# A change to a kernel

A Trainium2 kernel in Tile for eight cores. Each change is traced through the code before it is run; then its result is given, and at the end why.

## The inputs

From the reference program:

~~~python
kernel_name = 'mk_flamingo_gated_d1_seqx_r4_51d8a4'
~~~

The reference program's inputs, by name, type and shape, before any split over the cores:

~~~text
x: bfloat16 [16, 256, 256]
ctx_1024: bfloat16 [16, 256, 256]
g_xattn: bfloat16 [1]
g_ffn: bfloat16 [1]
L0_xattn_Wq: bfloat16 [256, 256]
L0_xattn_bq: bfloat16 [256]
L0_xattn_Wk: bfloat16 [256, 256]
L0_xattn_bk: bfloat16 [256]
L0_xattn_Wv: bfloat16 [256, 256]
L0_xattn_bv: bfloat16 [256]
L0_ffn_router_kernel_DE: bfloat16 [256, 8]
L0_ffn_kernel_gating_EDF: bfloat16 [8, 256, 512]
L0_ffn_kernel_up_EDF: bfloat16 [8, 256, 512]
L0_ffn_kernel_down_EFD: bfloat16 [8, 512, 256]
~~~

## The kernel

This version passes the check below.

~~~python
import concourse.bass as bass
import concourse.tile as tile
from concourse import mybir
F32 = mybir.dt.float32
BF16 = mybir.dt.bfloat16
AF = mybir.ActivationFunctionType
OP = mybir.AluOpType
AX = mybir.AxisListType
PSUM = bass.MemoryType.PSUM
P = 128
D = 256
H = 16
HD = 16
E = 8
F = 512
C = 128
EPS = 1e-5
def input_shard_spec():
    ax = ("core_a", "core_b", "hbm")
    return {"x": (ax, None, None), "ctx_1024": (ax, None, None)}
def kernel(tc, ins, outs):
    nc = tc.nc
    x, ctx = ins["x"], ins["ctx_1024"]
    out = outs[0]
    from contextlib import ExitStack
    I32 = mybir.dt.int32
    U32 = mybir.dt.uint32
    F16 = mybir.dt.float16
    ET = mybir.EngineType
    with ExitStack() as st:
        const = st.enter_context(tc.tile_pool(name="const", bufs=1))
        wpool = st.enter_context(tc.tile_pool(name="wpool", bufs=1))
        act = st.enter_context(tc.tile_pool(name="act", bufs=1))
        work = st.enter_context(tc.tile_pool(name="work", bufs=2))
        ps_m = st.enter_context(tc.tile_pool(name="ps_m", bufs=2, space=PSUM))
        ps_x = tc.tile_pool(name="ps_x", bufs=1, space=PSUM)
        ps_xp = ps_x.__enter__()
        def ctile(pool, shape, dt, name):
            return pool.tile(shape, dt, name=name, tag=name)
        def wtile(shape, dt, name, bufs=2):
            return work.tile(shape, dt, name=name, tag=name, bufs=bufs)
        def psum_m(shape, dt):
            return ps_m.tile(shape, dt, name="pm", tag="m")
        xbank = [ps_xp.tile([P, 512], F32, name=f"xb{i}", tag=f"xb{i}") for i in range(6)]
        xt = ctile(act, [P, 2, 2, D], BF16, "xt")
        ct = ctile(act, [P, 2, 2, D], BF16, "ct")
        bqrow = ctile(const, [1, D], BF16, "bqrow")
        bkrow = ctile(const, [1, D], BF16, "bkrow")
        gt = ctile(const, [P, 2], BF16, "gt")
        bvb = ctile(const, [P, D], BF16, "bvb")
        wr = ctile(const, [P, 2, E], BF16, "wr")
        w_in = {n: ctile(wpool, [P, 2, D], BF16, "raw" + n) for n in ("Wk", "Wq", "Wv")}
        wqT = ctile(wpool, [P, 2, D], BF16, "wqT")
        wkT = ctile(wpool, [P, 2, D], BF16, "wkT")
        wvT = ctile(wpool, [P, 2, D], BF16, "wvT")
        ident = ctile(const, [P, P], BF16, "ident")
        mhalf = ctile(const, [P, 2], F32, "mhalf")
        va = ctile(act, [P, 2, 2, H, HD + 1], BF16, "va")
        tg = ctile(const, [P, 2], F32, "tg")
        dume = ctile(const, [P, 1], F32, "dume")
        warm = ctile(const, [P, 512], BF16, "warm")
        bqk = ctile(const, [P, 4], F32, "bqk")
        hmask = ctile(const, [P, 8], F32, "hmask")
        mb0 = ctile(const, [P, 1], F32, "mb0")
        qraw = ctile(act, [P, 2, 2, 2 * P], BF16, "qraw")
        cT = ctile(act, [P, 2, 4, P], BF16, "cT")
        xnT = ctile(act, [P, 2, 4, P], BF16, "xnT")
        qT = ctile(act, [P, 2, 8, 2, 2 * P], BF16, "qT")
        kT = ctile(act, [P, 2, 2, 2 * P], BF16, "kT")
        x1 = ctile(act, [P, 2, 2, D], F32, "x1")
        mine = ctile(act, [P, 2, 2, D], BF16, "mine")
        xb = ctile(act, [P, 2, 2, D], F32, "xb")
        tbv = ctile(const, [P, D], F32, "tbv")
        identf = ctile(const, [P, P], F32, "identf")
        onesf = ctile(const, [P, P], F32, "onesf")
        tri = ctile(const, [P, P], BF16, "tri")
        ones = ctile(const, [P, P], BF16, "ones")
        iotac = ctile(const, [P, C, E], BF16, "iotac")
        iota8 = ctile(const, [P, E], F32, "iota8")
        wrc = ctile(const, [P, 2, E], F32, "wrc")
        wrf = ctile(const, [P, 2, E], F32, "wrf")
        den = ctile(act, [P, 2, 2, 2, 8], F32, "den")
        okm = ctile(act, [P, 1], BF16, "okm")
        nraw = ctile(act, [1, 2, E], F32, "nraw")
        code = ctile(act, [1, 2], I32, "code")
        codef = ctile(act, [1, 16], F32, "codef")
        codes = ctile(act, [1, 8, 16], F32, "codes")
        gcode = ctile(act, [1, 1], I32, "gcode")
        V, A, T, G = nc.vector, nc.scalar, nc.tensor, nc.gpsimd
        MS = tc.manual_schedule(engines={ET.PE, ET.Activation, ET.DVE, ET.Pool, ET.SP})
        MS.__enter__()
        def ldw(eng, n):
            eng.dma_start(out=w_in[n][:], in_=ins["L0_xattn_" + n].rearrange("(k p) d -> p k d", p=P))
        def ldx(b):
            nc.sync.dma_start(out=xt[:, b], in_=x[b].rearrange("(p j) d -> p j d", j=2))
        def ldc(b):
            nc.sync.dma_start(out=ct[:, b], in_=ctx[b].rearrange("(p j) d -> p j d", j=2))
        V.memset(warm[:], 1.0)
        V.memset(dume[:], 0.0)
        ldx(0)
        ldw(A, "Wk")
        ldc(0)
        ldw(A, "Wq")
        G.memset(ident[:], 0.0)
        G.affine_select(out=ident[:], in_=ident[:], compare_op=OP.not_equal, fill=1.0, base=0,
                        pattern=[[-1, P]], channel_multiplier=1)
        G.memset(mhalf[:], -0.5)
        G.memset(hmask[:], 1.0)
        G.affine_select(out=hmask[:], in_=hmask[:], compare_op=OP.is_ge, fill=0.0, base=0,
                        pattern=[[-HD, 8]], channel_multiplier=1)
        G.affine_select(out=hmask[:], in_=hmask[:], compare_op=OP.is_ge, fill=0.0, base=HD - 1,
                        pattern=[[HD, 8]], channel_multiplier=-1)
        G.memset(va[:, :, :, :, HD:HD + 1], 1.0)
        G.tensor_copy(out=identf[:], in_=ident[:])
        G.memset(onesf[:], 1.0 / D)
        nc.sync.dma_start(out=bkrow[:], in_=ins["L0_xattn_bk"].rearrange("(o f) -> o f", o=1))
        nc.sync.dma_start(out=bqrow[:], in_=ins["L0_xattn_bq"].rearrange("(o f) -> o f", o=1))
        A.activation(dume[:], dume[:], AF.Exp)
        ldw(nc.sync, "Wv")
        nc.sync.dma_start(out=gt[:, 0:1], in_=ins["g_xattn"][:].partition_broadcast(P))
        ldx(1)
        nc.sync.dma_start(out=bvb[:], in_=ins["L0_xattn_bv"][:].partition_broadcast(P))
        ldc(1)
        nc.sync.dma_start(out=wr[:], in_=ins["L0_ffn_router_kernel_DE"].rearrange("(k p) e -> p k e", p=P))
        nc.sync.dma_start(out=gt[:, 1:2], in_=ins["g_ffn"][:].partition_broadcast(P))
        wg, wu, wd = [], [], []
        for e in range(E):
            g_ = ctile(wpool, [P, 2, F], BF16, f"wg{e}")
            u_ = ctile(wpool, [P, 2, F], BF16, f"wu{e}")
            d_ = ctile(wpool, [P, 4, D], BF16, f"wd{e}")
            nc.sync.dma_start(out=g_[:], in_=ins["L0_ffn_kernel_gating_EDF"][e].rearrange("(k p) f -> p k f", p=P))
            nc.sync.dma_start(out=u_[:], in_=ins["L0_ffn_kernel_up_EDF"][e].rearrange("(k p) f -> p k f", p=P))
            nc.sync.dma_start(out=d_[:], in_=ins["L0_ffn_kernel_down_EFD"][e].rearrange("(k p) d -> p k d", p=P))
            wg.append(g_)
            wu.append(u_)
            wd.append(d_)
        def vcopy(out, in_):
            V.tensor_copy(out=out, in_=in_)
        def acopy(out, in_):
            A.copy(out=out, in_=in_)
        def ln_stats(srcs, tagp):
            n = len(srcs)
            mv = wtile([P, n, 2], F32, "mv" + tagp)
            bs = wtile([P, n, 6], F32, "bs" + tagp)
            for i, s in enumerate(srcs):
                V.bn_stats(out=bs[:, i], in_=s)
            for i, s in enumerate(srcs):
                V.bn_aggr(out=mv[:, i, :], in_=bs[:, i])
            ve = wtile([P, n], F32, "ve" + tagp)
            V.tensor_scalar(out=ve[:], in0=mv[:, :, 1], scalar1=EPS, scalar2=None, op0=OP.add)
            rs = wtile([P, n], F32, "rs" + tagp)
            G.tensor_tensor(out=rs[:], in0=ve[:], in1=mhalf[:, 0:n], op=OP.pow)
            return mv, rs
        def ln_apply(dst, srcs, mv, rs, eng=None):
            for j, s in enumerate(srcs):
                (eng or V).tensor_scalar(out=dst[:, j], in0=s, scalar1=mv[:, j, 0:1], scalar2=rs[:, j:j + 1],
                                op0=OP.subtract, op1=OP.mult)
        def w_transposes(n, dst, ev):
            pt = psum_m([P, 2, D], BF16)
            for dk in range(2):
                for ek in range(2):
                    T.transpose(out=pt[:, dk, ek * P:(ek + 1) * P], in_=w_in[n][:, ek, dk * P:(dk + 1) * P],
                                identity=ident[:])
            ev(out=dst[:], in_=pt[:])
        def xpose(src, b, dst, ev):
            pt = psum_m([P, 2, 2, P], BF16)
            for j in range(2):
                for dk in range(2):
                    T.transpose(out=pt[:, dk, j], in_=src[:, j, dk * P:(dk + 1) * P], identity=ident[:])
            ev(out=dst[:, :, 2 * b:2 * b + 2], in_=pt[:])
        def wq_of(dk, g):
            return wqT[:, dk, g * P:(g + 1) * P]
        def wk_of(dk, g):
            return wkT[:, dk, g * P:(g + 1) * P]
        def proj(b, dst, w_of, src, alloc, g0, ng, engs):
            pp = alloc([P, ng, 2 * P], F32)
            for gg in range(ng):
                for dk in range(2):
                    T.matmul(pp[:, gg], lhsT=w_of(dk, g0 + gg), rhs=src[:, dk, 2 * b:2 * b + 2].rearrange("p j t -> p (j t)"),
                             start=(dk == 0), stop=(dk == 1))
            raw = qraw if dst is qT else kT
            for gg in range(len(engs)):
                g = g0 + gg
                c = g if dst is qT else 2 + g
                bias = bqk[:, c:c + 1]
                if engs[gg] == "v":
                    V.tensor_scalar(out=raw[:, b, g], in0=pp[:, gg], scalar1=bias, scalar2=None, op0=OP.add)
                else:
                    A.activation(raw[:, b, g], pp[:, gg], AF.Identity, bias=bias)
            return pp
        def qmask(b, vs, g=None, eng=None):
            for v in vs:
                gs = slice(0, 2) if g is None else g
                (eng or V).tensor_scalar(out=qT[:, b, v, gs], in0=qraw[:, b, gs], scalar1=hmask[:, v:v + 1],
                                         scalar2=None, op0=OP.mult)
        def vproj(b):
            pv = psum_m([P, 2, D], F32)
            for j in range(2):
                for dk in range(2):
                    T.matmul(pv[:, j], lhsT=cT[:, dk, 2 * b + j], rhs=wvT[:, dk], start=(dk == 0), stop=(dk == 1))
            o, i_ = va[:, b, :, :, 0:HD], pv[:].rearrange("p j (h i) -> p j h i", h=H)
            if b == 0:
                V.tensor_scalar(out=o, in0=i_, scalar1=tg[:, 0:1], scalar2=None, op0=OP.mult)
            else:
                A.activation(o, i_, AF.Copy, scale=tg[:, 0:1])
        for i in range(5):
            T.matmul(xbank[4][:], lhsT=warm[:, 0:P], rhs=warm[:], start=True, stop=True)
        def xtile(i, bf):
            t = xbank[i]
            return lambda shape, dt: t[:].rearrange("p (g t) -> p g t", g=2)[:, 0:shape[1]]
        mv0, rs0 = ln_stats([xt[:, 0, j] for j in range(2)], "1")
        G.memset(tri[:], 1.0)
        G.affine_select(out=tri[:], in_=tri[:], compare_op=OP.is_gt, fill=0.0, base=0,
                        pattern=[[1, P]], channel_multiplier=-1)
        G.affine_select(out=tri[:], in_=tri[:], compare_op=OP.not_equal, fill=512.0, base=0,
                        pattern=[[-1, P]], channel_multiplier=1)
        G.memset(ones[:], 1.0)
        G.iota(iotac[:], pattern=[[1, C], [0, E]], base=0, channel_multiplier=0, allow_small_or_imprecise_dtypes=True)
        G.iota(iota8[:], pattern=[[1, E]], base=0, channel_multiplier=0, allow_small_or_imprecise_dtypes=True)
        w_transposes("Wk", wkT, vcopy)
        xpose(ct[:, 0], 0, cT, acopy)
        w_transposes("Wq", wqT, acopy)
        pb = psum_m([P, 4, 2], BF16)
        for g in range(4):
            T.transpose(out=pb[:, g, 0:1], in_=(bqrow, bkrow)[g // 2][:, (g % 2) * P:(g % 2 + 1) * P],
                        identity=ident[0:1, 0:1])
        xn0 = wtile([P, 2, D], BF16, "xn")
        ln_apply(xn0, [xt[:, 0, j] for j in range(2)], mv0, rs0)
        vcopy(out=bqk[:], in_=pb[:, :, 0])
        V.tensor_tensor(out=mb0[:], in0=bqk[:, 0:1], in1=hmask[:, 0:1], op=OP.mult)
        proj(0, kT, wk_of, cT, xtile(2, 0), 0, 2, "aa")
        xpose(xn0, 0, xnT, vcopy)
        w_transposes("Wv", wvT, acopy)
        pq = proj(0, qT, wq_of, xnT, xtile(0, 0), 0, 1, "")
        pr_ = proj(0, qT, wq_of, xnT, xtile(3, 0), 0, 1, "")
        A.activation(qT[:, 0, 0, 0], pq[:, 0], AF.Identity, scale=hmask[:, 0:1], bias=mb0[:, 0:1])
        V.tensor_scalar(out=qT[:, 0, 1, 0], in0=pr_[:, 0], scalar1=bqk[:, 0:1], scalar2=hmask[:, 1:2],
                        op0=OP.add, op1=OP.mult)
        A.activation(qraw[:, 0, 0], pq[:, 0], AF.Identity, bias=bqk[:, 0:1])
        proj(0, qT, wq_of, xnT, xtile(1, 0), 1, 1, "v")
        qmask(0, range(2, 4), 0)
        A.activation(tg[:, 0:1], gt[:, 0:1], AF.Tanh)
        ps_x.__exit__(None, None, None)
        ps_o = st.enter_context(tc.tile_pool(name="ps_o", bufs=1, space=PSUM, reuse_waits="tile"))
        ps_s = tc.tile_pool(name="ps_s", bufs=2, space=PSUM, reuse_waits="tile")
        ps_sp = ps_s.__enter__()
        def psum_s(shape, dt=F32):
            return ps_sp.tile(shape, dt, name="sc", tag="sc")
        def psum_o(i):
            return ps_o.tile([P, 512], F32, name=f"po{i}", tag=f"po{i}")
        mv1 = {}
        po = {}
        def scores(b, hp):
            G_, v2 = divmod(hp, 4)
            sc = psum_s([P, 2, 2, 2 * P])
            for i in range(2):
                for kt in range(2):
                    T.matmul(sc[:, i, kt], lhsT=kT[:, b, G_, kt * P:(kt + 1) * P], rhs=qT[:, b, 2 * v2 + i, G_],
                             start=True, stop=True)
            pr = wtile([P, 2, 2, 2 * P], BF16, "pr", 6)
            A.activation(pr[:], sc[:], AF.Exp, scale=0.25)
            return pr
        def po_view(b, G_):
            if (b, G_) not in po:
                po[b, G_] = psum_o(G_)
            return po[b, G_][:, 0:2 * 8 * (HD + 1)].rearrange("p (j h i) -> p j h i", j=2, h=8)
        def av(b, hp, pr):
            G_, v2 = divmod(hp, 4)
            pov = po_view(b, G_)
            for i in range(2):
                h = 8 * G_ + 2 * v2 + i
                for j in range(2):
                    for kt in range(2):
                        T.matmul(pov[:, j, h % 8], lhsT=pr[:, i, kt, j * P:(j + 1) * P], rhs=va[:, b, kt, h],
                                 start=(kt == 0), stop=(kt == 1))
        def attn_out(b, G_):
            pov = po_view(b, G_)
            rl = wtile([P, 2, 8], F32, "rl")
            V.reciprocal(out=rl[:], in_=pov[:, :, :, HD])
            at = wtile([P, 2, 8, HD], F32, "at")
            V.tensor_tensor(out=at[:], in0=pov[:, :, :, 0:HD],
                            in1=rl[:].unsqueeze(3).to_broadcast([P, 2, 8, HD]), op=OP.mult)
            d0 = 8 * HD * G_
            V.tensor_tensor(out=x1[:, b, :, d0:d0 + 8 * HD], in0=at[:].rearrange("p j h i -> p j (h i)"),
                            in1=xb[:, b, :, d0:d0 + 8 * HD], op=OP.add)
            V.tensor_copy(out=den[:, b, G_], in_=pov[:, :, :, HD])
        def range_check():
            cl = wtile([P, 4 * H], F32, "cl")
            dv = den[:].rearrange("p b g j h -> p (b g j h)")
            V.tensor_scalar(out=cl[:], in0=dv, scalar1=1e-25, scalar2=1e25, op0=OP.max, op1=OP.min)
            V.tensor_tensor(out=cl[:], in0=cl[:], in1=dv, op=OP.is_equal)
            V.tensor_reduce(out=okm[:], in_=cl[:], axis=AX.X, op=OP.min)
        def flags():
            pk = psum_m([P, 1], F32)
            T.matmul(pk[:], lhsT=ones[:], rhs=okm[:], start=True, stop=True)
            f2 = wtile([1, 1], F32, "f2")
            nm = wtile([1, 2], F32, "nm")
            V.tensor_scalar(out=f2[:], in0=pk[0:1, :], scalar1=P - 0.5, scalar2=2.0, op0=OP.is_lt, op1=OP.mult)
            V.tensor_reduce(out=nm[:], in_=nraw[:], axis=AX.X, op=OP.max)
            V.tensor_scalar(out=code[:], in0=nm[:], scalar1=C + 0.5, scalar2=f2[:, 0:1], op0=OP.is_gt, op1=OP.add)
            V.tensor_reduce(out=codef[:], in_=code[:].unsqueeze(1).to_broadcast([1, 16, 2]), axis=AX.X, op=OP.max)
        def share_flags():
            cc.remote_dma_broadcast_einops(codes[:], codef[:], remote_sem=cc.sems[3], repeat="R p f -> S p R f")
        def any_flag():
            cc.wait_inc(cc.sems[3], 16, acquire=[codes[:]])
            V.tensor_reduce(out=gcode[:], in_=codes[:].rearrange("p r f -> p (r f)"), axis=AX.X, op=OP.max)
        def route_steps(b, big):
            R = {}
            def s0():
                ptf = psum_m([P, 2, 2, P], F32)
                for j in range(2):
                    for dk in range(2):
                        T.transpose(out=ptf[:, dk, j], in_=x1[:, b, j, dk * P:(dk + 1) * P], identity=identf[:])
                x1T = wtile([P, 2, 2, P], F32, "x1T")
                big(out=x1T[:], in_=ptf[:])
                R["x1T"] = x1T
                R["mv"], R["rs"] = ln_stats([x1[:, b, j] for j in range(2)], "2")
            def s1():
                pl = psum_m([P, 2, E], F32)
                for j in range(2):
                    for dk in range(2):
                        T.matmul(pl[:, j], lhsT=R["x1T"][:, dk, j], rhs=wrc[:, dk], start=(dk == 0), stop=(dk == 1))
                lg = wtile([P, 2, E], F32, "lg")
                vcopy(out=lg[:], in_=pl[:])
                mx = wtile([P, 2, 8], F32, "mx")
                ix = wtile([P, 2, 8], U32, "ix")
                for j in range(2):
                    V.max(out=mx[:, j], in_=lg[:, j])
                for j in range(2):
                    V.max_index(out=ix[:, j], in_max=mx[:, j], in_values=lg[:, j])
                ixf = wtile([P, 2, 2], F32, "ixf")
                vcopy(out=ixf[:], in_=ix[:, :, 0:2])
                E12 = wtile([P, 2, 2, E], F32, "E12")
                V.tensor_tensor(out=E12[:].rearrange("p j k e -> p (j k) e"),
                                in0=iota8[:].unsqueeze(1).to_broadcast([P, 4, E]),
                                in1=ixf[:].rearrange("p j k -> p (j k)").unsqueeze(2).to_broadcast([P, 4, E]),
                                op=OP.is_equal)
                m2 = wtile([P, 2, E], BF16, "m2")
                V.tensor_tensor(out=m2[:], in0=E12[:, :, 0], in1=E12[:, :, 1], op=OP.add)
                hi = wtile([P, 2, D], BF16, "hi", 4)
                ln_apply(hi, [x1[:, b, j] for j in range(2)], R["mv"], R["rs"], G)
                zz = wtile([P, 2, 8], F32, "zz")
                G.tensor_tensor(out=zz[:], in0=mx[:], in1=mx[:, :, 0:1].to_broadcast([P, 2, 8]), op=OP.subtract)
                G.tensor_tensor(out=zz[:], in0=zz[:], in1=R["rs"][:].unsqueeze(2).to_broadcast([P, 2, 8]), op=OP.mult)
                R.update(m2=m2, E12=E12, hi=hi, zz=zz)
            def s2():
                m2 = R["m2"]
                pp = psum_m([P, 3, E], F32)
                T.matmul(pp[:, 0], lhsT=tri[:], rhs=m2[:, 0], start=True, stop=True)
                T.matmul(pp[:, 1], lhsT=ones[:], rhs=m2[:, 0], start=True, stop=False)
                T.matmul(pp[:, 1], lhsT=tri[:], rhs=m2[:, 1], start=False, stop=True)
                for j in range(2):
                    T.matmul(pp[:, 2], lhsT=ones[:], rhs=m2[:, j], start=(j == 0), stop=(j == 1))
                pos = wtile([P, 2, E], BF16, "pos")
                V.tensor_scalar(out=pos[:], in0=pp[:, 0:2], scalar1=-512.0, scalar2=None, op0=OP.add)
                nn = wtile([1, E], I32, "nn")
                V.tensor_copy(out=nraw[:, b], in_=pp[0:1, 2])
                V.tensor_scalar(out=nn[:], in0=pp[0:1, 2], scalar1=1.0, scalar2=float(C), op0=OP.max, op1=OP.min)
                S = wtile([P, 2, C, E], BF16, "S")
                for j in range(2):
                    V.tensor_tensor(out=S[:, j], in0=iotac[:], in1=pos[:, j].unsqueeze(1).to_broadcast([P, C, E]),
                                    op=OP.is_equal)
                R.update(pos=pos, nn=nn, S=S)
            def s3():
                tz = wtile([P, 2, 8], F32, "tz")
                A.activation(tz[:], R["zz"][:], AF.Tanh, scale=0.5)
                dn = wtile([P, 2, 8], F32, "dn")
                V.tensor_scalar(out=dn[:], in0=tz[:], scalar1=-1.0, scalar2=1.0, op0=OP.mult, op1=OP.add)
                V.reciprocal(out=dn[:], in_=dn[:])
                es = wtile([P, 2, 8], F32, "es")
                V.scalar_tensor_tensor(out=es[:], in0=tz[:], scalar=1.0, in1=dn[:], op0=OP.add, op1=OP.mult)
                p1 = wtile([P, 2], F32, "p1")
                V.tensor_reduce(out=p1[:], in_=es[:], axis=AX.X, op=OP.add)
                V.reciprocal(out=p1[:], in_=p1[:])
                dd = wtile([P, 2], F32, "dd")
                V.scalar_tensor_tensor(out=dd[:], in0=es[:, :, 1], scalar=-1.0, in1=p1[:], op0=OP.add, op1=OP.mult)
                R["dd"] = dd
            def s4():
                th = wtile([P, 2], F32, "th")
                A.activation(th[:], R["dd"][:], AF.Tanh, scale=-0.5)
                w12 = wtile([P, 2, 2], F32, "w12")
                G.tensor_scalar(out=w12[:, :, 0], in0=th[:], scalar1=0.5, scalar2=0.5, op0=OP.mult, op1=OP.add)
                G.tensor_scalar(out=w12[:, :, 1], in0=th[:], scalar1=-0.5, scalar2=0.5, op0=OP.mult, op1=OP.add)
                wa = wtile([P, 2, 2, E], F32, "wa")
                G.tensor_tensor(out=wa[:].rearrange("p j k e -> p (j k) e"),
                                in0=R["E12"][:].rearrange("p j k e -> p (j k) e"),
                                in1=w12[:].rearrange("p j k -> p (j k)").unsqueeze(2).to_broadcast([P, 4, E]),
                                op=OP.mult)
                wt = wtile([P, 2, E], BF16, "wt", 4)
                G.tensor_tensor(out=wt[:], in0=wa[:, :, 0], in1=wa[:, :, 1], op=OP.add)
                R["wt"] = wt
            return R, [s0, s1, s2, s3, s4]
        def gather(R, eg, evs):
            if eg == 0:
                R["xg"] = wtile([P, 2, E, C], BF16, "xg")
            for m in range(2):
                pg = psum_m([P, 4, C], F32)
                for j in range(2):
                    T.matmul(pg[:], lhsT=R["hi"][:, j, m * P:(m + 1) * P],
                             rhs=R["S"][:, j, :, 4 * eg:4 * eg + 4].rearrange("p c e -> p e c"),
                             start=(j == 0), stop=(j == 1))
                evs[m](out=R["xg"][:, m, 4 * eg:4 * eg + 4], in_=pg[:])
        def slot_weights(R):
            pw = psum_m([P, E], F32)
            for e in range(E):
                for j in range(2):
                    T.matmul(pw[:, e:e + 1], lhsT=R["S"][:, j, :, e], rhs=R["wt"][:, j, e:e + 1],
                             start=(j == 0), stop=(j == 1))
            R["wsl"] = wtile([P, E], F32, "wsl")
            vcopy(out=R["wsl"][:], in_=pw[:])
        def scat_t(R, eg, ev):
            if eg == 0:
                R["ST"] = wtile([P, E, 2, P], BF16, "ST")
            pt = psum_m([P, 4, 2, P], BF16)
            for ei in range(4):
                for j in range(2):
                    T.transpose(out=pt[:, ei, j], in_=R["S"][:, j, :, 4 * eg + ei], identity=ident[:])
            ev(out=R["ST"][:, 4 * eg:4 * eg + 4], in_=pt[:])
        def load_counts(b, R):
            _, regs = nc.values_load_multi_w_load_instructions(
                R["nn"][0:1, 0:E], engines=[ET.PE], min_val=1, max_val=C,
                skip_runtime_bounds_check_because="clamped to [1, C] where it is computed")
            sh = [T.shape_register(8 * b + e) for e in range(E)]
            for q in range(2):
                T.move_shape(sh[4 * q:4 * q + 4], [[(1, regs[4 * q + i])] for i in range(4)])
            R["sh"] = sh
        def ffn_in(R, e):
            pgu = fbank[e % 2]
            for gu, w in ((0, wg), (1, wu)):
                for f in range(4):
                    for dk in range(2):
                        o, r = pgu[gu][:, f], R["xg"][:, dk, e]
                        o, r = o.shape_from_register(R["sh"][e]), r.shape_from_register(R["sh"][e])
                        T.matmul(o, lhsT=w[e][:, dk, f * P:(f + 1) * P], rhs=r, start=(dk == 0), stop=(dk == 1))
            sg = wtile([P, 4, C], BF16, "sg", 3)
            A.activation(sg[:], pgu[0][:], AF.Silu)
            hT = wtile([P, 4, C], BF16, "hT", 4)
            V.tensor_tensor(out=hT[:], in0=pgu[1][:], in1=sg[:], op=OP.mult)
            return hT
        def ffn_out(R, e, hT):
            if e == 0:
                R["ys"] = wtile([P, E, D], BF16, "ys")
            py = psum_m([P, D], F32)
            for f in range(4):
                T.matmul(py[:], lhsT=hT[:, f], rhs=wd[e][:, f], start=(f == 0), stop=(f == 3))
            A.activation(R["ys"][:, e], py[:], AF.Copy, scale=R["wsl"][:, e:e + 1])
        def scatter(R, e):
            if e == 0:
                R["pf"] = [psum_o(0), psum_o(1)]
            for j in range(2):
                T.matmul(R["pf"][j][:, 0:D], lhsT=R["ST"][:, e, j], rhs=R["ys"][:, e], start=(e == 0), stop=(e == E - 1))
        def finish(b, R):
            for j in range(2):
                V.scalar_tensor_tensor(out=mine[:, b, j], in0=R["pf"][j][:, 0:D], scalar=tg[:, 1:2], in1=x1[:, b, j],
                                       op0=OP.mult, op1=OP.add)
        def stage_weights(e):
            g_, u_, d_ = wtile([P, 2, F], BF16, "sw_g", 1), wtile([P, 2, F], BF16, "sw_u", 1), wtile([P, 4, D], BF16, "sw_d", 1)
            one = bass.ds(e, 1)
            nc.sync.dma_start(out=g_[:], in_=ins["L0_ffn_kernel_gating_EDF"][one].rearrange("o (k p) f -> p (o k) f", p=P))
            nc.sync.dma_start(out=u_[:], in_=ins["L0_ffn_kernel_up_EDF"][one].rearrange("o (k p) f -> p (o k) f", p=P))
            nc.sync.dma_start(out=d_[:], in_=ins["L0_ffn_kernel_down_EFD"][one].rearrange("o (k p) d -> p (o k) d", p=P))
            return g_, u_, d_
        def swiglu(ws, xin, k):
            pgu = fbank[k]
            for gu in range(2):
                for f in range(4):
                    for dk in range(2):
                        T.matmul(pgu[gu][:, f], lhsT=ws[gu][:, dk, f * P:(f + 1) * P], rhs=xin[:, dk],
                                 start=(dk == 0), stop=(dk == 1))
            sg = wtile([P, 4, C], BF16, "sgr", 1)
            A.activation(sg[:], pgu[0][:], AF.Silu)
            hT = wtile([P, 4, C], BF16, "hTr", 1)
            V.tensor_tensor(out=hT[:], in0=pgu[1][:], in1=sg[:], op=OP.mult)
            py = psum_m([P, D], F32)
            for f in range(4):
                T.matmul(py[:], lhsT=hT[:, f], rhs=ws[2][:, f], start=(f == 0), stop=(f == 3))
            return py
        def overflow(b, R):
            mxn = wtile([1, 8], F32, "mxn")
            mxi = wtile([1, 8], U32, "mxi")
            V.max(out=mxn[:], in_=nraw[:, b])
            V.max_index(out=mxi[:], in_max=mxn[:], in_values=nraw[:, b])
            ni = wtile([1, 8], I32, "ni")
            V.tensor_copy(out=ni[:], in_=mxn[:])
            ei = wtile([1, 8], I32, "ei")
            V.tensor_copy(out=ei[:], in_=mxi[:])
            for k in range(3):
                n = nc.values_load(ni[0:1, k:k + 1], min_val=0, max_val=2 * P,
                                   skip_runtime_bounds_check_because="counts of 256 tokens")
                with tc.If(n > C):
                    e = nc.values_load(ei[0:1, k:k + 1], min_val=0, max_val=E - 1,
                                       skip_runtime_bounds_check_because="index of one of E values")
                    ws = stage_weights(e)
                    pc = wtile([P, 2], F32, "pc")
                    wc = wtile([P, 2], BF16, "wc")
                    V.tensor_scalar(out=pc[:], in0=R["pos"][:, :, bass.ds(e, 1)].rearrange("p j o -> p (j o)"),
                                    scalar1=-float(C), scalar2=None, op0=OP.add)
                    V.tensor_copy(out=wc[:], in_=R["wt"][:, :, bass.ds(e, 1)].rearrange("p j o -> p (j o)"))
                    S2 = wtile([P, 2, C], BF16, "S2")
                    ST2 = wtile([P, 2, P], BF16, "ST2")
                    xg2 = wtile([P, 2, C], BF16, "xg2")
                    for j in range(2):
                        V.tensor_scalar(out=S2[:, j], in0=iotac[:, :, 0], scalar1=pc[:, j:j + 1], scalar2=None,
                                        op0=OP.is_equal)
                    pg = psum_m([P, 2, C], F32)
                    for m in range(2):
                        for j in range(2):
                            T.matmul(pg[:, m], lhsT=R["hi"][:, j, m * P:(m + 1) * P], rhs=S2[:, j],
                                     start=(j == 0), stop=(j == 1))
                    acopy(out=xg2[:], in_=pg[:])
                    pw = psum_m([P, 1], F32)
                    for j in range(2):
                        T.matmul(pw[:], lhsT=S2[:, j], rhs=wc[:, j:j + 1], start=(j == 0), stop=(j == 1))
                    ws2 = wtile([P, 1], F32, "ws2")
                    vcopy(out=ws2[:], in_=pw[:])
                    pt = psum_m([P, 2, P], BF16)
                    for j in range(2):
                        T.transpose(out=pt[:, j], in_=S2[:, j], identity=ident[:])
                    vcopy(out=ST2[:], in_=pt[:])
                    py = swiglu(ws, xg2, 0)
                    ys2 = wtile([P, D], BF16, "ys2")
                    A.activation(ys2[:], py[:], AF.Copy, scale=ws2[:, 0:1])
                    pa = psum_m([P, 2, D], F32)
                    for j in range(2):
                        T.matmul(pa[:, j], lhsT=ST2[:, j], rhs=ys2[:], start=True, stop=True)
                    for j in range(2):
                        V.scalar_tensor_tensor(out=mine[:, b, j], in0=pa[:, j], scalar=tg[:, 1:2], in1=mine[:, b, j],
                                               op0=OP.mult, op1=OP.add)
        def safe_attention():
            qv, kv = qT[:].rearrange("p b v g t -> p (b v g) t"), kT[:].rearrange("p b g t -> p (b g) t")
            vv = va[:].rearrange("p b kt h i -> p kt b h i")
            with tc.For_i(0, 2, 1) as b:
                with tc.For_i(0, 8, 1) as v:
                    for G_ in range(2):
                        qc, kc = wtile([P, 2 * P], BF16, "qc"), wtile([P, 2 * P], BF16, "kc")
                        vcopy(out=qc[:], in_=qv[:, bass.ds(b * 16 + v * 2 + G_, 1)].rearrange("p o t -> p (o t)"))
                        vcopy(out=kc[:], in_=kv[:, bass.ds(b * 2 + G_, 1)].rearrange("p o t -> p (o t)"))
                        hd = v + 8 * G_
                        for j in range(2):
                            ps = psum_m([P, 2 * P], F32)
                            T.matmul(ps[:], lhsT=qc[:, j * P:(j + 1) * P], rhs=kc[:], start=True, stop=True)
                            nm = wtile([P, 1], F32, "rnm")
                            V.tensor_reduce(out=nm[:], in_=ps[:], axis=AX.X, op=OP.max)
                            V.tensor_scalar(out=nm[:], in0=nm[:], scalar1=-0.25, scalar2=None, op0=OP.mult)
                            ex = wtile([P, 2, P], BF16, "rex")
                            A.activation(ex[:], ps[:].rearrange("p (k t) -> p k t", k=2), AF.Exp, scale=0.25,
                                         bias=nm[:, 0:1])
                            pt = psum_m([P, 2, P], BF16)
                            for kt in range(2):
                                T.transpose(out=pt[:, kt], in_=ex[:, kt], identity=ident[:])
                            pT = wtile([P, 2, P], BF16, "rpT")
                            vcopy(out=pT[:], in_=pt[:])
                            pv = psum_m([P, HD + 1], F32)
                            for kt in range(2):
                                T.matmul(pv[:], lhsT=pT[:, kt],
                                         rhs=vv[:, kt, bass.ds(b, 1), bass.ds(hd, 1)].rearrange("p o q i -> p (o q i)"),
                                         start=(kt == 0), stop=(kt == 1))
                            rl = wtile([P, 1], F32, "rrl")
                            V.reciprocal(out=rl[:], in_=pv[:, HD:HD + 1])
                            xo = x1[:, bass.ds(b, 1), j, bass.ds(hd * HD, HD)].rearrange("p o i -> p (o i)")
                            xi = xb[:, bass.ds(b, 1), j, bass.ds(hd * HD, HD)].rearrange("p o i -> p (o i)")
                            V.scalar_tensor_tensor(out=xo, in0=pv[:, 0:HD], scalar=rl[:, 0:1], in1=xi,
                                                   op0=OP.mult, op1=OP.add)
        def dense_experts(b):
            hiT = wtile([P, 2, 2, P], BF16, "hiT", 1)
            wts = wtile([P, 2, E], F32, "wts", 1)
            acc = wtile([P, 2, D], F32, "acc", 1)
            R, rs_ = route_steps(b, vcopy)
            rs_[0]()
            rs_[1]()
            rs_[3]()
            rs_[4]()
            vcopy(out=wts[:], in_=R["wt"][:])
            for j in range(2):
                pt = psum_m([P, 2, P], BF16)
                for dk in range(2):
                    T.transpose(out=pt[:, dk], in_=R["hi"][:, j, dk * P:(dk + 1) * P], identity=ident[:])
                vcopy(out=hiT[:, j], in_=pt[:])
            V.memset(acc[:], 0.0)
            with tc.For_i(0, E, 1) as e:
                ws = stage_weights(e)
                we = wtile([P, 2], F32, "we")
                vcopy(out=we[:], in_=wts[:, :, bass.ds(e, 1)].rearrange("p j o -> p (j o)"))
                for j in range(2):
                    py = swiglu(ws, hiT[:, j], j)
                    V.scalar_tensor_tensor(out=acc[:, j], in0=py[:], scalar=we[:, j:j + 1], in1=acc[:, j],
                                           op0=OP.mult, op1=OP.add)
            for j in range(2):
                V.scalar_tensor_tensor(out=mine[:, b, j], in0=acc[:, j], scalar=tg[:, 1:2], in1=x1[:, b, j],
                                       op0=OP.mult, op1=OP.add)
        def load_code(at):
            return nc.values_load(at, min_val=0, max_val=3,
                                  skip_runtime_bounds_check_because="a sum of 2 * (0 or 1) and 0 or 1")
        def rare(b, R):
            cv = load_code(code[0:1, b:b + 1])
            with tc.If(cv > 0):
                with tc.If(cv < 2) as cmp:
                    overflow(b, R)
                with cmp.Else():
                    if b == 0:
                        safe_attention()
                    dense_experts(b)
        from concourse.libnrt import ArmIdentity
        from concourse.kernels.custom_comms.operand import get_peer_info
        pa_of = {}
        for q in range(128):
            a = ArmIdentity(q, n=128)
            pa_of[a.logical] = a.pa
        every = ctile(act, [P, 2, 8, 2, D], BF16, "every")
        ov = out.rearrange("(r b) (p j) d -> b p r j d", b=2, j=2)
        def send(b, parts, cc, sems, enter):
            for arm in tc.SwitchCoreId(engines=[ET.Pool, ET.SP], n=128):
                rank = arm.logical % 8
                base = arm.logical - rank
                if rank:
                    info = get_peer_info(arm.pa, pa_of[base])
                    for sem, js in zip(sems, parts):
                        cc.remote_dma(every[:, b, rank, js], mine[:, b, js],
                                      remote_sem=sem, pid=info.peer_pid, routing_id=info.peer_routing_id,
                                      dma_engine_mask=info.peer_dma_mask)
                else:
                    if enter:
                        cc.wait_entry_barrier(synchronizes=[])
                    nc.sync.dma_start(out=ov[b][:, 0], in_=mine[:, b])
                    total = sum(bin(get_peer_info(pa_of[base + r], arm.pa).peer_dma_mask).count("1")
                                for r in range(1, 8))
                    for sem, js in zip(sems, parts):
                        cc.wait_inc(sem, total, acquire=[every[:, b, 1:8, js]])
                        nc.sync.dma_start(out=ov[b][:, 1:8, js], in_=every[:, b, 1:8, js])
        def b1_stats():
            mv1["s"] = ln_stats([xt[:, 1, j] for j in range(2)], "1")
        def b1_xn():
            mv1["xn"] = wtile([P, 2, D], BF16, "xn")
            ln_apply(mv1["xn"], [xt[:, 1, j] for j in range(2)], *mv1["s"])
        def xb_prep():
            G.tensor_scalar(out=tbv[:], in0=bvb[:], scalar1=tg[:, 0:1], scalar2=None, op0=OP.mult)
            for b in range(2):
                for j in range(2):
                    G.tensor_tensor(out=xb[:, b, j], in0=xt[:, b, j], in1=tbv[:], op=OP.add)
            G.tensor_copy(out=wrf[:], in_=wr[:])
        def router_centre():
            pwm = psum_m([P, E], F32)
            for dk in range(2):
                T.matmul(pwm[:], lhsT=onesf[:], rhs=wrf[:, dk], start=(dk == 0), stop=(dk == 1))
            V.tensor_tensor(out=wrc[:], in0=wrf[:], in1=pwm[:].unsqueeze(1).to_broadcast([P, 2, E]), op=OP.subtract)
        R0, r0 = route_steps(0, vcopy)
        R1, r1 = route_steps(1, acopy)
        def p1(dst, w_of, src, engs):
            return lambda: proj(1, dst, w_of, src, psum_m, 0, 2, engs)
        def dummy(b, G_, n=1):
            def f():
                for _ in range(n):
                    po_view(b, G_)
                    T.matmul(po[b, G_][:, 272:512], lhsT=warm[:, 0:P], rhs=warm[:, 0:240], start=True, stop=True)
            return f
        fill = {
            0: [lambda: qmask(0, range(4, 8), 0), lambda: qmask(0, range(4, 8), 1, G), lambda: vproj(0), b1_stats],
            1: [lambda: xpose(ct[:, 1], 1, cT, acopy), xb_prep, lambda: qmask(0, range(0, 2), 1), b1_xn,
                lambda: qmask(0, range(2, 4), 1)],
            3: [lambda: xpose(mv1["xn"], 1, xnT, vcopy)],
            4: [p1(kT, wk_of, cT, "av"), dummy(0, 0, 1)],
            5: [p1(qT, wq_of, xnT, "aa"), lambda: attn_out(0, 0)],
            6: [lambda: vproj(1), lambda: qmask(1, range(4, 8), 1, G), lambda: qmask(1, range(0, 4))],
            7: [lambda: qmask(1, range(4, 8), 0), router_centre],
            8: [lambda: attn_out(0, 1), dummy(1, 0, 1)],
            9: [dummy(1, 0, 1)],
            10: [r0[0]],
            11: [r0[1]],
            12: [dummy(1, 0, 2)],
            13: [r0[2], lambda: attn_out(1, 0)],
            14: [lambda: load_counts(0, R0)],
            15: [lambda: gather(R0, 0, (vcopy, acopy)), r0[3]],
        }
        avs = {2: (0, 1), 3: (2,), 4: (3,), 5: (4,), 6: (5,), 7: (6,), 8: (7,), 9: (8,), 10: (9,), 11: (10,), 12: (11,), 13: (12,), 14: (13,)}
        prs = {}
        N = 16
        prs[0] = scores(0, 0)
        for p in range(N):
            if p + 1 < N:
                prs[p + 1] = scores((p + 1) // 8, (p + 1) % 8)
            for q in avs.get(p, ()):
                av(q // 8, q % 8, prs.pop(q))
            for f in fill.get(p, ()):
                f()
        av(1, 6, prs.pop(14))
        av(1, 7, prs.pop(15))
        A.activation(dume[:], dume[:], AF.Silu)
        r0[4]()
        attn_out(1, 1)
        ps_s.__exit__(None, None, None)
        ps_f = st.enter_context(tc.tile_pool(name="ps_f", bufs=1, space=PSUM, reuse_waits="tile"))
        fbank = [[ps_f.tile([P, 4, C], F32, name=f"f{i}{k}", tag=f"f{i}{k}") for k in range(2)] for i in range(2)]
        for fb in fbank:
            for f_ in fb:
                T.matmul(f_[:], lhsT=warm[:, 0:P], rhs=warm[:], start=True, stop=True)
        A.activation(tg[:, 1:2], gt[:, 1:2], AF.Tanh)
        RR = (R0, R1)
        mfill = {
            0: [lambda: gather(R0, 1, (vcopy, acopy))],
            1: [lambda: scat_t(R0, 0, vcopy), lambda: slot_weights(R0)],
            2: [r1[0], range_check],
            3: [r1[1], lambda: scat_t(R0, 1, acopy)],
            4: [r1[2]],
            5: [flags],
            6: [lambda: load_counts(1, R1), lambda: gather(R1, 0, (acopy, vcopy)), r1[3]],
            7: [lambda: gather(R1, 1, (acopy, vcopy)), r1[4]],
            8: [lambda: slot_weights(R1), lambda: scat_t(R1, 0, vcopy)],
            9: [lambda: scat_t(R1, 1, acopy)],
        }
        sfill = {11: (), 12: (8, 9)}
        hs = {}
        for s in range(2 * E + 3):
            if s == 6:
                cm = tc.collective(replica_groups=[list(range(8))], shared_outs=[every[:], codes[:]], sems=4)
                cc = cm.__enter__()
                share_flags()
            if s == 12:
                any_flag()
            if s == 15:
                gv = load_code(gcode[0:1, 0:1])
            if s < 2 * E:
                hs[s] = ffn_in(RR[s // E], s % E)
            for f in mfill.get(s, ()):
                f()
            if 0 <= s - 2 < 2 * E:
                ffn_out(RR[(s - 2) // E], (s - 2) % E, hs.pop(s - 2))
            for q in sfill.get(s, (s - 3,) if s >= 3 else ()):
                scatter(RR[q // E], q % E)
                if q == E - 1:
                    finish(0, R0)
                    MS.__exit__(None, None, None)
                    send(0, [slice(0, 2)], cc, cc.sems[0:1], True)
                    MS = tc.manual_schedule(engines={ET.PE, ET.Activation, ET.DVE, ET.Pool, ET.SP})
                    MS.__enter__()
        finish(1, R1)
        MS.__exit__(None, None, None)
        send(1, [slice(0, 1), slice(1, 2)], cc, cc.sems[1:3], True)
        cm.__exit__(None, None, None)
        with tc.If(gv > 0, preferred_fallthrough_block=False):
            rare(0, R0)
            rare(1, R1)
            with tc.collective(replica_groups=[list(range(8))], shared_outs=[every[:]], sems=2) as cc:
                for b in range(2):
                    send(b, [slice(0, 2)], cc, cc.sems[b:b + 1], b == 0)
~~~

## The check

Each version is built for the chip and then run in the instruction-level simulator with its race detector on. The run must end, and the outputs must be finite and agree with the reference within bounds. A version can fail by a data race, a semaphore race, a deadlock, NaN or inf, wrong values, a read of memory that it has not written, or a refusal by the build. The simulator fills memory that was never written with NaN and refuses most reads of bytes that still belong to an earlier tile. Tile gives a tile its slot at its first write; tiles of one tag take their slots in the order in which the code first writes them, while other ready work may be reordered; a deadlock over slots is found when the kernel is built. The race detector takes semaphore waits and drains, with what follows from them, as order. Queue order serves between TensorE's matmuls and transposes, except in the row-tile case below; on another engine it does not order a compute instruction's write after an earlier compute instruction's read, whatever the distance. It also counts as data races, when nothing orders them, two engines on one PSUM bank and 32-partition quadrant, reads included; two matmuls from different row tiles of one tiling mode into one bank and quadrant; and two Pool instructions in which different Q7 cores both read or both write the same 16 partitions, the cores being counted from each operand's start partition. A wait on an engine's compute instruction covers its earlier compute instructions. Most reads of SBUF or PSUM bytes last written under another tensor's name are refused, padding included.

## Change 1, to the kernel above

~~~diff
--- before.py
+++ after.py
@@ -305,7 +305,7 @@
             cc.wait_inc(cc.sems[3], 16, acquire=[codes[:]])
             V.tensor_reduce(out=gcode[:], in_=codes[:].rearrange("p r f -> p (r f)"), axis=AX.X, op=OP.max)
         def route_steps(b, big):
-            R = {}
+            R = {"b": b}
             def s0():
                 ptf = psum_m([P, 2, 2, P], F32)
                 for j in range(2):
@@ -395,19 +395,16 @@
                 R["xg"] = wtile([P, 2, E, C], BF16, "xg")
             for m in range(2):
                 pg = psum_m([P, 4, C], F32)
-                for j in range(2):
-                    T.matmul(pg[:], lhsT=R["hi"][:, j, m * P:(m + 1) * P],
-                             rhs=R["S"][:, j, :, 4 * eg:4 * eg + 4].rearrange("p c e -> p e c"),
-                             start=(j == 0), stop=(j == 1))
+                for ei in range(4):
+                    e = 4 * eg + ei
+                    for j in range(2):
+                        T.matmul(pg[:, ei].shape_from_register(R["sh"][e]), lhsT=R["hi"][:, j, m * P:(m + 1) * P],
+                                 rhs=R["S"][:, j, :, e].shape_from_register(R["sg"][e]),
+                                 start=(j == 0), stop=(j == 1))
                 evs[m](out=R["xg"][:, m, 4 * eg:4 * eg + 4], in_=pg[:])
-        def slot_weights(R):
-            pw = psum_m([P, E], F32)
-            for e in range(E):
-                for j in range(2):
-                    T.matmul(pw[:, e:e + 1], lhsT=R["S"][:, j, :, e], rhs=R["wt"][:, j, e:e + 1],
-                             start=(j == 0), stop=(j == 1))
-            R["wsl"] = wtile([P, E], F32, "wsl")
-            vcopy(out=R["wsl"][:], in_=pw[:])
+        def weigh(R, j):
+            V.tensor_tensor(out=R["S"][:, j], in0=R["S"][:, j],
+                            in1=R["wt"][:, j].unsqueeze(1).to_broadcast([P, C, E]), op=OP.mult)
         def scat_t(R, eg, ev):
             if eg == 0:
                 R["ST"] = wtile([P, E, 2, P], BF16, "ST")
@@ -423,7 +420,10 @@
             sh = [T.shape_register(8 * b + e) for e in range(E)]
             for q in range(2):
                 T.move_shape(sh[4 * q:4 * q + 4], [[(1, regs[4 * q + i])] for i in range(4)])
-            R["sh"] = sh
+            sg = [T.shape_register(16 + e) for e in range(E)]
+            for q in range(2):
+                T.move_shape(sg[4 * q:4 * q + 4], [[(E, regs[4 * q + i])] for i in range(4)])
+            R["sh"], R["sg"] = sh, sg
         def ffn_in(R, e):
             pgu = fbank[e % 2]
             for gu, w in ((0, wg), (1, wu)):
@@ -443,15 +443,16 @@
             py = psum_m([P, D], F32)
             for f in range(4):
                 T.matmul(py[:], lhsT=hT[:, f], rhs=wd[e][:, f], start=(f == 0), stop=(f == 3))
-            A.activation(R["ys"][:, e], py[:], AF.Copy, scale=R["wsl"][:, e:e + 1])
+            A.copy(out=R["ys"][:, e], in_=py[:])
         def scatter(R, e):
             if e == 0:
-                R["pf"] = [psum_o(0), psum_o(1)]
+                R["pf"] = psum_o(R["b"])
             for j in range(2):
-                T.matmul(R["pf"][j][:, 0:D], lhsT=R["ST"][:, e, j], rhs=R["ys"][:, e], start=(e == 0), stop=(e == E - 1))
+                T.matmul(R["pf"][:, j * D:(j + 1) * D], lhsT=R["ST"][:, e, j], rhs=R["ys"][:, e],
+                         start=(e == 0 and j == 0), stop=(e == E - 1), skip_group_check=True)
         def finish(b, R):
             for j in range(2):
-                V.scalar_tensor_tensor(out=mine[:, b, j], in0=R["pf"][j][:, 0:D], scalar=tg[:, 1:2], in1=x1[:, b, j],
+                V.scalar_tensor_tensor(out=mine[:, b, j], in0=R["pf"][:, j * D:(j + 1) * D], scalar=tg[:, 1:2], in1=x1[:, b, j],
                                        op0=OP.mult, op1=OP.add)
         def stage_weights(e):
             g_, u_, d_ = wtile([P, 2, F], BF16, "sw_g", 1), wtile([P, 2, F], BF16, "sw_u", 1), wtile([P, 4, D], BF16, "sw_d", 1)
@@ -697,17 +698,16 @@
         RR = (R0, R1)
         mfill = {
             0: [lambda: gather(R0, 1, (vcopy, acopy))],
-            1: [lambda: scat_t(R0, 0, vcopy), lambda: slot_weights(R0)],
+            1: [lambda: weigh(R0, 0), lambda: weigh(R0, 1), lambda: scat_t(R0, 0, vcopy)],
             2: [r1[0], range_check],
             3: [r1[1], lambda: scat_t(R0, 1, acopy)],
             4: [r1[2]],
             5: [flags],
             6: [lambda: load_counts(1, R1), lambda: gather(R1, 0, (acopy, vcopy)), r1[3]],
             7: [lambda: gather(R1, 1, (acopy, vcopy)), r1[4]],
-            8: [lambda: slot_weights(R1), lambda: scat_t(R1, 0, vcopy)],
+            8: [lambda: weigh(R1, 0), lambda: weigh(R1, 1), lambda: scat_t(R1, 0, vcopy)],
             9: [lambda: scat_t(R1, 1, acopy)],
         }
-        sfill = {11: (), 12: (8, 9)}
         hs = {}
         for s in range(2 * E + 3):
             if s == 6:
@@ -724,7 +724,7 @@
                 f()
             if 0 <= s - 2 < 2 * E:
                 ffn_out(RR[(s - 2) // E], (s - 2) % E, hs.pop(s - 2))
-            for q in sfill.get(s, (s - 3,) if s >= 3 else ()):
+            for q in ((s - 3,) if s >= 3 else ()):
                 scatter(RR[q // E], q % E)
                 if q == E - 1:
                     finish(0, R0)
~~~

### Trace

1. The diff hunk by hunk.
 - `R = {"b": b}`: the batch index is kept in the route dictionary.
 - `gather`: one matmul pair over all `pg[:]` becomes, per expert `ei`, a pair into `pg[:, ei].shape_from_register(R["sh"][e])` with moving operand `R["S"][:, j, :, e].shape_from_register(R["sg"][e])`. The evacuation `evs[m](out=R["xg"][:, m, 4 * eg:4 * eg + 4], in_=pg[:])` stays. PSUM tag "m", 2 slots.
 - `slot_weights` goes, with `pw` and `wsl`; `weigh(R, j)` multiplies `S[:, j]` by `wt` in place.
 - `load_counts`: eight more shape registers, 16 to 23, with step `E` and the same counts.
 - `ffn_out`: `A.copy` in place of a scaled activation.
 - `scatter`: one tile `psum_o(R["b"])` holds both j halves; one start flag for the bank.
 - `finish`: reads the two halves of that tile.
 - `mfill` and `sfill`: `weigh` in place of `slot_weights`; the delay of q = 8 is dropped.

2. `R["b"]`. R0 has 0 and R1 has 1. `R.update(...)` in s1 and s2 sets other keys. `dense_experts` makes its own R and never calls `scatter`. Closed.

3. Order of the shape registers. `load_counts(0, R0)` is in `fill[14]` and `gather(R0, 0, ...)` in `fill[15]`, so `sh` and `sg` exist. `gather(R0, 1, ...)` runs at s = 0. `load_counts(1, R1)` runs at s = 6, rewriting registers 16 to 23, then `gather(R1, 0)` at s = 6 and `gather(R1, 1)` at s = 7. The last R0 user of `sg` is at s = 0, so no R0 matmul meets R1's counts. `sh` uses `8 * b + e`, 0 to 7 and 8 to 15, so R0's counts survive for `ffn_in` at s = 7. Whether register index 23 exists is not printed; no printed line refuses it.

4. Shapes of the new gather operands. `S` is `[P, 2, C, E]`, so `S[:, j, :, e]` steps by E = 8 elements for C = 128 elements; `[(E, regs[...])]` gives step 8 and count n. `pg[:, ei]` has step 1 and `[(1, regs[...])]` gives count n. Both cover n columns, 1 ≤ n ≤ 128. lhsT is `hi[:, j, m * P:(m + 1) * P]`, 128 by 128 bf16. Operands lie in SBUF and the output in PSUM; shapes agree.

5. Accumulation inside `pg`. For ei = 0, j = 0 starts and j = 1 adds; then ei = 1 starts. By the Trainium skill on PSUM a first matmul clears the written bits of the whole bank on its quadrants but not the data. Group 0 is finished before group 1 starts, so nothing is lost on the written columns. Closed by `start=(j == 0), stop=(j == 1)` being innermost.

6. Which columns of `pg` does anything write? For expert e the matmuls write columns 0 to n_e − 1 of the 128 in `pg[:, ei]`. n_e comes from `nn`, the expert's count clamped to [1, 128]. For one batch element there are 256 tokens and two choices each, so the counts sum to 512 over eight experts; full coverage would need 8 × 128 = 1024. After the clamp some expert of the eight must still stay below 128. Typical counts near 64 leave about half of each 128-column stripe unwritten. The old code wrote all 128 columns, with zeros where no token had that slot, because `S` is zero there.

7. Who else fills the tail of `pg` under that name? `pg = psum_m([P, 4, C], F32)` is a fresh tile of tag "m" for each m, on a slot of a two-buffer ring. There is no memset and no full-width matmul into it. Earlier users of the slot were other tiles, such as those of `route_steps`, `xpose` or `proj`. The tail therefore holds either an earlier tile's bytes or bytes never written.

8. Does the read reach the tail? `evs[m](..., in_=pg[:])` reads all 4 × 128 columns: `vcopy` for m = 0, `acopy` for m = 1. The comparison is with `ffn_in`, which also writes only n columns and then reads `pgu[0][:]` in full. There the tiles are `fbank`, made once, and every bank is first written in full by `T.matmul(f_[:], lhsT=warm[:, 0:P], rhs=warm[:], start=True, stop=True)` under the same name. `pg` has no such first write. The check refuses most reads of bytes that still belong to an earlier tile and fills never-written memory with NaN. The consumer `ffn_in` reads only n columns of `xg`, so the values would not matter, but the evacuating read itself is at fault. This is followed to a failure: the first gather whose experts include one with n < 128.

9. Which trip? `gather(R0, 0, ...)` at p = 15 covers experts 0 to 3 and `gather(R0, 1, ...)` experts 4 to 7. At least one of the two must contain a short expert, and with ordinary routing the first one does.

10. `weigh`. At s = 1 `S` is multiplied in place after both R0 gathers (p = 15 and s = 0) and before `scat_t(R0, 0)` at s = 1 and `scat_t(R0, 1)` at s = 3. For R1 the gathers are at s = 6 and 7, `r1[4]` sets `wt` at s = 7, and `weigh` is at s = 8. The write after the PE reads is ordered by Tile's semaphores. The weight moves from the slot rows of `ys` to the columns of `ST`: slot c of token t carries wt[t, e], the same product up to bf16 rounding. The broadcast `wt[:, j].unsqueeze(1)` is [P, C, E], as `S[:, j]` is. Closed.

11. `overflow` uses `R["pos"]`, `R["wt"]`, `R["hi"]` and its own `S2`, not the weighted `S`. Closed.

12. `scatter` sharing a bank. At e = 0, j = 0 starts and clears the bank's bits; j = 1 has no start, meets clear bits at columns 256 to 511 and overwrites; e = 1 to 7 add. The Trainium skill's PSUM page lists this idiom: the flag only on the first matmul issued there, with disjoint columns. R0 uses po0, whose last reader is `attn_out(1, 0)`; R1 uses po1, last read in `attn_out(1, 1)`. The two batches no longer share banks, so dropping `sfill` leaves q = 8 at s = 11 free of the reads of `finish(0, R0)`.

13. Timing of q = 8: `ffn_out(R1, 0)` runs at s = 10 and `ST` for R1 is made at s = 8 and 9, before s = 11. `A.copy` reads a fully written `py` into bf16 `ys`. The tail of `hT` holds finite values from `fbank`, and the matching rows of `ST` are zero. Closed.

14. Weighing. The weighted `ST`, the single `pf` bank and the register order hold. The partial write of `pg` followed by the full `in_=pg[:]` does not: the counts' sum of 512 makes an unwritten tail certain on every schedule, and no line fills it. It is met at the end of the attention phase, before any scatter. The forecast is a refused read of bytes not written under that tile; a build refusal of the extra shape registers is the lesser possibility.

Verdict before the run: it reads memory that it has not written, or goes out of bounds (chance of passing: 6 in 100).

### Result

The version read memory that it had not written, or went out of bounds.

~~~text
concourse.bass_interp.WorkerFailure: Worker process crashed during simulation: 1 (exit code 1), 2 (exit code 1), 3 (exit code 1), 4 (exit code 1), 5 (exit code 1), 6 (exit code 1), 7 (exit code 1), 8 (exit code 1)
Worker 1 raised RuntimeError: Attempt to read data for psum tensor pm_757 (id: 42) accessed memory that's potentially conflicting with
- pm_479 (line 43, id: 25)
(The other workers' errors are in this exception's `raised`, and on stderr.)
~~~

## Trying a fix

Step 8 found this fault: pm_757 is the tile being read, likely a gather's `pg`, and pm_479 the earlier tile whose bytes remain in its tail. The repair tried here writes the whole of `pg` under its own name; a memset keeps the counted matmuls short.

~~~diff
--- before.py
+++ after.py
@@ -396,4 +396,5 @@
             for m in range(2):
                 pg = psum_m([P, 4, C], F32)
+                V.memset(pg[:], 0.0)
                 for ei in range(4):
                     e = 4 * eg + ei
~~~

Each `pg` is zeroed in full before its matmuls; start flags clear bits, not data, so the tails stay readable and finite through `in_=pg[:]`. Tile orders the memset, the matmuls and the copy, and the slot count is unchanged. The new risk is Vector sharing the bank with TensorE, which those waits cover. A later fault in the unseen part, in the rewritten registers 16 to 23 or the shared scatter bank, is the larger risk. Chance of passing: 85 in 100.

The patched version passed the check.

The message does not name the reading line, but the memset of `pg` is the only line added and the refusal is gone, so pm_757 was a gather's `pg`. The run confirms that writing all of `pg` under its own name satisfies the check, and that nothing after the gathers fails there; the patched version was not run on a chip. The patch cures the refused read and keeps the counted matmuls. The zeros reach only columns of `xg` that no matmul reads, so by the code no output value depends on them. It adds some Vector work: eight memsets of 512 columns, each ahead of its matmuls. A full-width `warm` matmul into `pg`, as for `fbank`, would also write it all, but with counts near 64 it would add back about as many matmul columns as the change saves.

## Why change 1 failed

The rule comes from the check's own text, not from a skill page: most reads may not touch bytes that still belong to an earlier tile. Before the change each matmul into `pg[:]` wrote all 4 × 128 columns, with zeros for empty slots, so the full-width evacuation read only its own tile's bytes.

On a chip the stale tail would only be copied into `xg`, whose one reader, `ffn_in`, takes `r.shape_from_register(R["sh"][e])`, n columns. By the code the values never matter, so only the checker objects (not run).

The trace in hindsight. The forecast reached the fault by its real cause. Steps 6 to 8 decided it. The recount of 512 against 1024 columns holds, as does step 9's claim that at least one gather of a pair has a short expert. One detail of step 8 is false in general: `vcopy` for m = 0 and `acopy` for m = 1 holds for R0's gathers only, as R1's calls pass `(acopy, vcopy)`; nothing turns on it.

Step 3 left open whether shape register 23 is accepted. The failing version got past the build, and the patched version passes with registers 16 to 23 still in use by the gathers, so that closes. The patched version also keeps `weigh`, the single `pf` bank and the dropped `sfill`, which steps 10, 12 and 13 had cleared. Step 14's lesser possibility, a build refusal, did not occur.

To carry over. When a matmul's output is narrowed by a shape register, compare the columns it writes with those the evacuation of the same PSUM tile reads; a fresh pool tile needs a write to every column that is read, so either fill its full width first or narrow the read, where a long-lived tile that was filled once in full has had those writes.
